# A change to a kernel

A Trainium2 kernel in raw Bass for eight cores. Each change is traced through the code before it is run; then its result is given, and at the end why.

## The inputs

From the reference program:

~~~python
kernel_name = 'mk_seq_preln_d1_jaxref_2048_b43df5'
~~~

The reference program's inputs, by name, type and shape, before any split over the cores:

~~~text
L0_attn_x: float32 [4, 4096, 2048]
L0_attn_Wq: float32 [2048, 2048]
L0_attn_bq: float32 [2048]
L0_attn_Wk: float32 [2048, 2048]
L0_attn_bk: float32 [2048]
L0_attn_Wv: float32 [2048, 2048]
L0_attn_bv: float32 [2048]
L0_attn_Wo: float32 [2048, 2048]
L0_attn_bo: float32 [2048]
L0_ffn_w_gate: float32 [8192, 2048]
L0_ffn_w_up: float32 [8192, 2048]
L0_ffn_w_down: float32 [2048, 8192]
~~~

## The kernel

This version passes the check below. Parts that the changes do not touch are left out, as marked.

~~~python
import numpy as np
from contextlib import ExitStack
import concourse.bass as bass
import concourse.mybir as mybir
from concourse.bass_utils import run_bass_kernel_spmd
F32 = mybir.dt.float32
BF16 = mybir.dt.bfloat16
FP8 = mybir.dt.float8e4
I32 = mybir.dt.int32
AF = mybir.ActivationFunctionType
ALU = mybir.AluOpType
AX = mybir.AxisListType
D = 2048
S = 4096
NH = 16
DH = 128
DF = 8192
OWN = 2048
NIC = D // 128
NTB = OWN // 128
NW = OWN // 512
NT = S // 128
# ... lines 23 to 35 left out
RND = float(3 * 2 ** 22)
# ... lines 37 to 39 left out
class Serial:
    def __init__(self, eng, sem):
        self.eng, self.sem, self.n = eng, sem, 0
    def step(self, inst):
        inst.then_inc(self.sem, 1)
        self.n += 1
        return inst
    def settle(self):
        if self.n:
            self.eng.wait_ge(self.sem, self.n)
def build():
    nc = bass.Bass("TRN2", target_bir_lowering=False)
    st = ExitStack()
    def din(name, shape):
        return nc.dram_tensor(name, shape, F32, kind="ExternalInput")
# ... lines 55 to 59 left out
    d_bias = din("bias", [128, 4 * NH])
    d_bvb = din("bvb", [128, D])
# ... lines 62 to 65 left out
    d_pos = din("pos", [128, 160])
    d_qpos = din("qpos", [128, 128])
    d_jcol = din("jcol", [128, 4])
    d_ident = din("ident", [128, 128])
    d_out = nc.dram_tensor("out", [OWN, D], F32, kind="ExternalOutput")
    d_qT = nc.dram_tensor("qTd", [NH, 128, OWN], BF16)
    d_kT = nc.dram_tensor("kTd", [NH, 128, S], BF16)
    d_v = nc.dram_tensor("vd", [S, D], BF16)
    d_x1 = nc.dram_tensor("x1d", [OWN, D], F32)
    d_h = nc.dram_tensor("hd", [NW, DF // 512, 128, 2048], F32)
    d_wdt = nc.dram_tensor("wdtd", [4, 8, 128, 4096], FP8)
    def sem(name):
        return st.enter_context(nc.semaphore(name))
# ... lines 79 to 82 left out
    ps = nc.alloc_psum_tensor("ps", [128, 4096], F32)
    pb = [ps[:, i * 512:(i + 1) * 512] for i in range(8)]
    g_identf = const("g_identf", 0, [128, 128], F32)
    g_identb = const("g_identb", 512, [128, 128], BF16)
    g_onesb = const("g_onesb", 768, [128, 128], BF16)
    g_ones128 = const("g_ones128", 1024, [128, 128], F32)
# ... lines 89 to 91 left out
    g_swn, g_inv, g_rnd, g_nrnd = g_mean[:, 0:3], g_mean[:, 3:6], g_mean[:, 6:7], g_mean[:, 7:8]
    g_rec127 = const("g_rec127", 1728, [128, 1], F32)
    g_jcol = const("g_jcol", 1760, [128, 4], F32)
    g_bias = const("g_bias", 1792, [128, 4 * NH], F32)
# ... lines 96 to 102 left out
    bvb = rest("bvb", 49152, [128, D], F32)
# ... lines 104 to 109 left out
    qposb = rest("qposb", 70400, [128, 128], F32)
    c_pos = rest("c_pos", 73728, [128, 160], F32)
# ... lines 112 to 130 left out
    m_c = sem("m_c")
    m_id = sem("m_id")
    m_bv = sem("m_bv")
    m_x = [sem("m_x0"), sem("m_x1")]
    m_wv = [sem(f"m_wv{c}") for c in range(4)]
# ... lines 136 to 195 left out
    def half(name, off, shape, dt):
# ... lines 197 to 253 left out
    HEADS = [(slice(0, FIRST), nrm[:, 0:2 * NH].rearrange("p (a h) -> p a h", a=2)[:, :, 0:FIRST]),
             (slice(FIRST, NH), nrm[:, 0:2 * NH].rearrange("p (a h) -> p a h", a=2)[:, :, FIRST:NH])]
# ... lines 256 to 267 left out
    with nc.Block() as block:
        @block.sync
        def _(Y):
            def head_load(h):
# ... lines 272 to 281 left out
                    Y.wait_ge(t_pv, PER * (h - 1))
                for part in range(4):
                    src = d_v.ap()[part * 1024:(part + 1) * 1024, h * 128:(h + 1) * 128]
                    Y.dma_start(vb[sl][:, part * 1024:(part + 1) * 1024].rearrange("p (kb d) -> p kb d", kb=8),
# ... lines 286 to 298 stand in the diff
            for u in range(NU):
                h, w, key = UNITS[u]
                Y.wait_ge(v_ro, u + 1)
                dst = (d_kT if key else d_qT).ap()[h, :, w * 512:(w + 1) * 512]
                Y.dma_start(dst, ro[u % 4][:]).then_inc(m_ro[u % 4], 16)
# ... lines 304 to 326 left out
            for b in range(NTB):
# ... lines 328 to 330 left out
                if b >= 2:
                    Y.dma_start(d_x1.ap()[(b - 2) * 128:(b - 1) * 128, :], x1b[b % 2][:]).then_inc(m_x1[b % 2], 16)
            for b in (NTB - 2, NTB - 1):
                Y.wait_ge(v_x1, 4 * (b + 1))
                Y.dma_start(d_x1.ap()[b * 128:(b + 1) * 128, :], x1b[b % 2][:]).then_inc(m_x1[b % 2], 16)
            for i in range(2):
                Y.wait_ge(m_x1[i], 16 * (NTB // 2))
        @block.gpsimd
        def _(G):
# ... lines 340 to 394 left out
        def _(T):
# ... lines 396 to 403 left out
            for kind, i, c in SEQ:
                if kind == "T":
# ... lines 406 to 409 left out
                    for ic in range(NIC):
                        tr = T.transpose(pb[ic // 8].bitcast(BF16)[:, (ic % 8) * 128:(ic % 8 + 1) * 128],
# ... lines 412 to 421 left out
                for ic in range(NIC):
                    at = ((i // 4) * NIC + ic) * 512 + (i % 4) * 128
                    mm = T.matmul(pb[2 + n % 6], xT[:, at:at + 128], wv[c][:, ic * 512:(ic + 1) * 512],
# ... lines 425 to 427 left out
            for u in range(NU):
# ... lines 429 to 438 left out
                for ic in range(NIC):
                    at = (w * NIC + ic) * 512
                    mm = T.matmul(pb[2 + u % 4], wh[g % 3][:, ic * 128:(ic + 1) * 128], xT[:, at:at + 512],
# ... lines 442 to 447 left out
            def score(i):
# ... lines 449 to 457 left out
                for other in range(2):
                    at = (16 * other + j) * 128
                    mm = T.matmul(pb[2 * (i % 2) + other][:, c0:512], kb[sl][:, at:at + 128],
                                  qb[sl][:, t * 512 + c0:(t + 1) * 512], start=True, stop=True)
                mm.then_inc(t_qk, 1)
            def value(i):
# ... lines 464 to 475 left out
                for other in range(2):
                    at = (16 * other + j) * 128
                    E = Eb[i % NE][:, 512 * other + c0:512 * (other + 1)]
                    T.matmul(pb[4 + b % 2][:, c0:512], vb[sl][:, at:at + 128], E, start=(j == 0 and other == 0),
                             stop=(last and other == 1))
                    mm = T.matmul(pb[6 + b % 2][:, c0:512], g_onesb[:], E, start=(j == 0 and other == 0),
                                  stop=(last and other == 1))
                mm.then_inc(t_pv, 1)
            def transposes(b):
# ... lines 485 to 488 left out
                for ic in range(NIC):
                    tr = T.transpose(pb[6 + ic // 8].bitcast(BF16)[:, (ic % 8) * 128:(ic % 8 + 1) * 128],
# ... lines 491 to 499 left out
            T.matmul(pb[0][:, 0:3], g_ones128[:], tot[:], start=True, stop=True).then_inc(t_tot, 1)
            T.wait_ge(v_ctx, 4 * NH)
            T.wait_ge(m_wo, 64)
            for b in range(NTB):
                for c in range(4):
# ... lines 505 to 509 left out
                    for h in range(NH):
                        at = ((b // 4) * NIC + h) * 512 + (b % 4) * 128
                        mm = T.matmul(pb[u % 6], ctxT[:, at:at + 128], Wo[:, h * D + c * 512:h * D + (c + 1) * 512],
                                      start=(h == 0), stop=(h == NH - 1))
                    mm.then_inc(t_o, 1)
                    if c == 0 and b >= 2:
                        transposes(b - 2)
            transposes(NTB - 2)
            transposes(NTB - 1)
        @block.scalar
        def _(A):
            own = Serial(A, a_own0)
            def bounds(part):
                cols, both = HEADS[part]
# ... lines 524 to 526 left out
                A.activation(nrm[:, 2 * NH:3 * NH][:, cols], nrm[:, 2 * NH:3 * NH][:, cols], AF.Exp, bias=0.0,
                             scale=0.5).then_inc(a_bnd, 1)
            def norm(i):
                A.wait_ge(v_stat, i + 1)
                own.step(A.activation(lnr[:, i:i + 1], lnr[:, i:i + 1], AF.Ln))
                own.settle()
                A.activation(lnr[:, i:i + 1], lnr[:, i:i + 1], AF.Exp, bias=0.0, scale=-0.5).then_inc(a_rstd, 1)
                A.wait_ge(v_shift, i + 1)
                if i >= 2:
                    A.wait_ge(t_tr, i - 1)
                A.activation(xn[i % 2][:], xb[i % 2][:], AF.Identity, bias=lnsh[:, i:i + 1],
                             scale=lnr[:, i:i + 1]).then_inc(a_norm, 1)
# ... lines 539 to 550 stand in the diff
            A.activation(r_S[:], c_w2[:], AF.Sin).then_inc(a_sin, 1)
            A.wait_ge(v_arg, 2)
            A.activation(r_C[:], c_w2[:], AF.Sin).then_inc(a_sin, 1)
            for u in range(NU):
                h, w, key = UNITS[u]
                at = (3 if key else 1) * NH + h
# ... lines 557 to 561 left out
                src = pb[2 + u % 4]
                A.activation(qs[u % 2][0:64, :], src[64:128, :], AF.Identity, bias=g_bias[0:64, at:at + 1])
                A.activation(qs[u % 2][64:128, :], src[0:64, :], AF.Identity, bias=g_bias[64:128, at:at + 1]).then_inc(a_sw, 1)
# ... lines 565 to 570 left out
            own = Serial(A, a_own3)
            def sums(b):
                A.wait_ge(v_x1, 4 * b + 4)
                own.settle()
                own.step(A.activation(dump[:], x1b[b % 2][:], AF.Identity, accum_out=sw[0][:, b:b + 1]))
                own.settle()
                A.activation(dump[:], x1b[b % 2][:], AF.Square, accum_out=sw[1][:, b:b + 1]).then_inc(a_sum, 1)
                A.wait_ge(a_sum, b + 1)
            def centre(b):
                A.wait_ge(v_var, b + 1)
                own.step(A.activation(sw[3][:, b:b + 1], sw[3][:, b:b + 1], AF.Ln))
                own.settle()
# ... lines 583 to 591 left out
            def evict(b):
                A.wait_ge(t_xi, b + 1)
                at = (b // 4) * NIC * 512
                dst = ctxT[:, at:at + 8 * 512].rearrange("p (c t) -> p c t", c=8)[:, :, (b % 4) * 128:(b % 4 + 1) * 128]
# ... lines 596 to 598 left out
            for i, (h, t, j) in enumerate(PAIRS):
# ... lines 600 to 603 left out
                src = ps[:, 1024 * (i % 2):1024 * (i % 2 + 1)]
# ... lines 605 to 615 left out
        def _(V):
# ... lines 617 to 629 left out
            def stats(i):
                e = i % 2
                V.wait_ge(m_x[e], 16 * (i // 2 + 1))
                own.settle()
                for s in range(4):
                    own.step(V.bn_stats(ln6[e][:, 6 * s:6 * s + 6], xb[e][:, s * 512:(s + 1) * 512]))
                own.settle()
                own.step(V.bn_aggr(lnmv[:, 2 * i:2 * i + 2], ln6[e][:]))
                own.settle()
                V.tensor_scalar(lnr[:, i:i + 1], lnmv[:, 2 * i + 1:2 * i + 2], 1e-5, None, ALU.add).then_inc(v_stat, 1)
            def shift(i):
                V.wait_ge(a_rstd, i + 1)
                V.scalar_tensor_tensor(lnsh[:, i:i + 1], lnmv[:, 2 * i:2 * i + 1], -1.0, lnr[:, i:i + 1], ALU.mult,
                                       ALU.mult).then_inc(v_shift, 1)
# ... lines 644 to 694 left out
            def table(b):
                o, at = b // 16, (b % 16) * 128
# ... lines 697 to 704 left out
            def chain(s):
                if s == 0:
                    freq()
                elif s < 5:
                    angle(s - 1, True, False)
                elif s == 5:
                    V.wait_ge(a_sin, 1)
                    angle(0, False, True)
                elif s < 9:
# ... lines 714 to 718 left out
            def value_out(n, c):
                V.wait_ge(t_v, n + 1)
                if n == 0:
                    V.wait_ge(m_bv, 16)
                if n >= 4:
                    V.wait_ge(m_vs[n % 4], 16 * (n // 4))
                V.tensor_tensor(vs[n % 4][:], pb[2 + n % 6], bvb[:, c * 512:(c + 1) * 512], ALU.add).then_inc(v_v, 1)
            def bounds(part):
                cols, both = HEADS[part]
                per_head = g_nmax[:].rearrange("p (h k) -> p h k", h=NH)[:, cols, :]
                nk, nq, half_log = nrm[:, 0:NH][:, cols], nrm[:, NH:2 * NH][:, cols], nrm[:, 2 * NH:3 * NH][:, cols]
                V.wait_ge(v_nm, LASTM[part])
                own.step(V.tensor_reduce(nk, per_head[:, :, 0:8], AX.X, ALU.max))
                own.settle()
                V.tensor_reduce(nq, per_head[:, :, 8:12], AX.X, ALU.max).then_inc(v_bnd, 1)
                V.wait_ge(a_bnd, 2 * part + 1)
                V.tensor_tensor(half_log, nk, nq, ALU.add).then_inc(v_bnd, 1)
                V.wait_ge(a_bnd, 2 * part + 2)
                V.tensor_scalar(g_negB[:, cols], half_log, -SCALE, None, ALU.mult).then_inc(v_negB, 1)
            def norm_max(u):
                V.wait_ge(t_nm, u + 1)
                V.tensor_reduce(g_nmax[:, column(u):column(u) + 1], pb[6 + u % 2], AX.X, ALU.max).then_inc(v_nm, 1)
            stats(0)
            shift(0)
# ... lines 743 to 755 stand in the diff
                    chain(n - 66)
                if 96 <= n < 112:
                    table(n - 80)
                n += 1
            for u in range(NU):
                h, w, key = UNITS[u]
                e, o, at = u % 2, w // 4, (w % 4) * 512
                V.wait_ge(a_sw, u + 1)
                bc = (2 if key else 0) * NH + h
                V.scalar_tensor_tensor(t1[e][:], pb[2 + u % 4], g_bias[:, bc:bc + 1], tabC[o][:, at:at + 512], ALU.add,
                                       ALU.mult).then_inc(v_t1, 1)
                V.tensor_tensor(qs[e][:], qs[e][:], tabS[o][:, at:at + 512], ALU.mult).then_inc(v_t2, 1)
# ... lines 768 to 776 left out
                V.tensor_tensor(ro[u % 4][:], t1[e][:], qs[e][:], ALU.add).then_inc(v_ro, 1)
# ... lines 778 to 781 left out
            own = Serial(V, v_own3)
            def mask(i):
                b, c0 = 4 * PAIRS[i][0] + PAIRS[i][1], first_col(i)
                V.wait_ge(a_exp, i + 1)
                E = columns(Eb[i % NE][:], c0, 128)
                V.tensor_tensor(E, E, g_masks[:].rearrange("p (a q) -> p a q", a=2), ALU.mult).then_inc(v_mask, 1)
            def invert(b, part):
# ... lines 789 to 791 left out
                sl = slice(256 * part, 256 * part + 256)
                V.reciprocal(rec[b % 2][:, sl], pb[6 + b % 2][:, sl]).then_inc(v_rec, 1)
            def context(b):
                at = ((b % 4) * NIC + b // 4) * 512
# ... lines 796 to 834 left out
            def evict(b):
                V.wait_ge(t_xi, b + 1)
                at = ((b // 4) * NIC + 8) * 512
                dst = ctxT[:, at:at + 8 * 512].rearrange("p (c t) -> p c t", c=8)[:, :, (b % 4) * 128:(b % 4 + 1) * 128]
# ... lines 839 to 885 left out
    NQ = 2 * (DF // 256)
    def place(name, off, shape, dt):
        return nc.alloc_sbuf_tensor_at(name, shape, dt, offset=XBASE + off)
    hacc = place("hacc", 199136, [128, OWN], F32)
    diag = [place(f"diag{i}", 207328 + 512 * i, [128, 128], F32) for i in range(2)]
    colg = place("colg", 208352, [128, NTB], F32)
    colu = place("colu", 208416, [128, NTB], F32)
    with nc.Block() as block:
# ... lines 894 to 899 left out
        sg = [place(f"sg{i}", 184320 + 2048 * i, [128, 512], F32) for i in range(3)]
        hb = [place(f"hb{i}", 190464 + 2048 * i, [128, 512], F32) for i in range(4)]
        m_wf = [sem(f"m_wf{i}") for i in range(3)]
        m_wds = [sem("m_wds0"), sem("m_wds1")]
        m_h = [sem(f"m_h{i}") for i in range(4)]
# ... lines 905 to 911 left out
        a_tern = sem("a_tern")
        v_cmb = sem("v_cmb")
        v_xs = sem("v_xs")
        t_m = sem("t_m")
        a_cp = sem("a_cp")
        v_s = sem("v_s")
        v_p = sem("v_p")
# ... lines 919 to 922 left out
        v_max = sem("v_max")
        PROD = [(5, "B11", "c"), (6, "B22", "d"), (4, "s1", "a"), (3, "s4", "c"), (0, "s3", "d"), (2, "s7", "c"),
                (1, "s6", "d")]
        COMB = [(5, 1, 3, ALU.add), (6, 0, 2, ALU.add), (4, 0, 3, ALU.add), (2, 2, 3, ALU.subtract),
# ... lines 927 to 929 left out
        def tokens(p, name):
            base = 2 * p * 8192
            at = {"B11": 0, "s4": 4096, "s3": 8192, "B22": 12288}
            if name in at:
                return ctxT[:, base + at[name]:base + at[name] + 4096]
            return xs[p][("s1", "s6", "s7").index(name)][:]
        def comb_index(q, m, k):
            return 2 * k + m if q == 0 else 10 * q + 5 * m + k
        def quad_jobs(i):
# ... lines 939 to 944 stand in the diff
            FIRSTJ.append(len(JOBS))
            JOBS += quad_jobs(i)
        NJOB = len(JOBS)
        def jobs_of(i):
            return list(range(FIRSTJ[i], FIRSTJ[i] + len(quad_jobs(i))))
        @block.gpsimd
        def _(G):
            G.memset(hacc[:], 0.0).then_inc(g_ones, 1)
        @block.sync
        def _(Y):
            def load(j):
                if j >= NJOB:
                    return
                m, q, k = JOBS[j]
                if j >= 3:
                    Y.wait_ge(a_tern, j - 2)
# ... lines 961 to 965 left out
            def done(j):
                m, ti, k = JOBS[j]
                if m == 2:
                    Y.wait_ge(a_tern, j + 1)
                    for c in range(4):
                        Y.dma_start(d_wdt.ap()[c, ti // 8, :, (ti % 8) * 512:(ti % 8 + 1) * 512],
                                    wdb[ti % 2][:, c * 512:(c + 1) * 512]).then_inc(m_wds[ti % 2], 16)
                load(j + 3)
            def store(i, n):
                f, w = 2 * (i // 2) + KIND[n][0], 2 * (i % 2) + KIND[n][1]
                if n < 2:
                    Y.wait_ge(v_p, 10 * i + 4 + 2 * n)
                else:
                    Y.wait_ge(v_h, 2 * i + n - 1)
                Y.dma_start(d_h.ap()[w, f // 4, :, (f % 4) * 512:(f % 4 + 1) * 512], hb[n][:]).then_inc(m_h[n], 16)
            for j in range(3):
# ... lines 982 to 991 stand in the diff
                store(i, 1)
                for j in jobs[2:3]:
                    done(j)
                store(i, 2)
            store(NQ - 1, 3)
            for n in range(4):
# ... lines 998 to 1003 stand in the diff
                return pb[4 + m] if name == "c" else pb[2 * m + i % 2] if name == "d" else pb[6 + m]
            def ready(i, b, m):
                q, p = i // 2, i % 2
                at = PROD[b][0]
                if p == 0:
                    for k in range(5):
                        if COMB[k][0] == at:
                            T.wait_ge(v_cmb, comb_index(q, m, k) + 1)
                if q == 0 and b >= 2:
                    T.wait_ge(v_xs, 5 * p + (0, 0, 1, 3, 5, 2, 4)[b])
                if b == 0:
                    if i >= 1:
                        T.wait_ge(v_p, 10 * (i - 1) + 7 + m)
                elif b == 1:
                    if i >= 2:
                        T.wait_ge(v_p, 10 * (i - 2) + 9 + m)
                elif b == 2:
                    if i >= 1:
                        T.wait_ge(v_p, 10 * (i - 1) + 1 + m)
                    else:
                        T.wait_ge(v_cg, NW)
                elif b in (3, 4):
                    if b == 3:
                        T.wait_ge(a_cp, 2 * i + 1 + m)
                    else:
# ... lines 1029 to 1034 stand in the diff
                        T.wait_ge(v_diag, b + 1)
                        T.matmul(pb[CGB[b // 4]][:, (b % 4) * 128:(b % 4 + 1) * 128], g_ones128[:], diag[b % 2][:],
                                 start=True, stop=True).then_inc(t_rows, 1)
                for b, (at, name, bk) in enumerate(PROD):
                    for m in range(2):
                        ready(i, b, m)
                        W, x = Wp[m][i // 2 % 2], tokens(i % 2, name)
                        for ic in range(8):
                            mm = T.matmul(bank(i, m, bk), W[:, 1024 * at + 128 * ic:1024 * at + 128 * (ic + 1)],
# ... lines 1044 to 1049 stand in the diff
                return pb[4 + m] if name == "c" else pb[2 * m + i % 2]
            def copy(i, m):
                A.wait_ge(t_m, 14 * i + m + 1)
                if i:
                    A.wait_ge(v_p, 10 * (i - 1) + 9 + m)
# ... lines 1055 to 1059 left out
            def ternary(j):
                m, q, k = JOBS[j]
                A.wait_ge(v_clip, j + 1)
                if m == 2:
                    if q >= 2:
                        A.wait_ge(m_wds[q % 2], 64 * (q // 2))
                    dst = wdb[q % 2][:]
                else:
                    if q >= 2:
                        A.wait_ge(t_m, 28 * (q - 1))
                    dst = Wp[m][q % 2][:, 2048 * k:2048 * (k + 1)]
                A.activation(dst, wfb[j % 3][:], AF.Identity, bias=g_nrnd, saturate=False).then_inc(a_tern, 1)
            def silu(i, n):
                o = 4 * i + n
                if n < 2:
                    A.wait_ge(v_p, 10 * i + (3 if n == 0 else 5))
# ... lines 1076 to 1078 left out
            def magnitude(i, n):
                o = 4 * i + n
                if n < 2:
                    A.wait_ge(v_p, 10 * i + 4 + 2 * n)
# ... lines 1083 to 1090 left out
            for i in range(NQ):
# ... lines 1092 to 1110 left out
                    rounding(j)
                magnitude(i, 1)
                silu(i, 2)
                for j in jobs[2:3]:
                    ternary(j)
# ... lines 1116 to 1121 stand in the diff
            def clip(j):
                V.wait_ge(a_rnd, j + 1)
                V.tensor_scalar(wfb[j % 3][:], wfb[j % 3][:], RND - 1.0, RND + 1.0, ALU.max, ALU.min).then_inc(v_clip, 1)
            def combine(q, m, k):
                dst, x, y, op = COMB[k]
                W = Wp[m][q % 2]
                to, one, two = [W[:, 1024 * n:1024 * n + 1024] for n in (dst, x, y)]
                n = comb_index(q, m, k)
                if k == 0:
                    V.wait_ge(a_tern, 1 + max(j for j in range(NJOB) if JOBS[j][:2] == (m, q)))
                    if q >= 2:
                        V.wait_ge(t_m, 28 * (q - 1))
# ... lines 1134 to 1136 left out
            def rest_sum(i, m):
                V.wait_ge(t_m, 14 * i + 3 + m)
                V.wait_ge(a_cp, 2 * i + 1 + m)
                V.tensor_tensor(Ta[m][:], bank(i, m, "d"), Ta[m][:], ALU.add).then_inc(v_s, 1)
            def token_sum(p, part):
                dst, x, y, op = [("s1", "B11", "B22", ALU.add), ("s7", "s4", "B22", ALU.add),
                                 ("s4", "s4", "B11", ALU.subtract), ("s6", "B11", "s3", ALU.add),
                                 ("s3", "s3", "B22", ALU.subtract)][part]
                if part in (2, 4):
                    V.wait_ge(v_xs, 5 * p + part)
                V.tensor_tensor(tokens(p, dst), tokens(p, x), tokens(p, y), op).then_inc(v_xs, 1)
            def bank(i, m, name):
                return pb[4 + m] if name == "c" else pb[2 * m + i % 2] if name == "d" else pb[6 + m]
            def left(i, m):
                V.wait_ge(t_m, 14 * i + 5 + m)
                V.wait_ge(v_s, 2 * i + m + 1)
                V.tensor_tensor(Ta[m][:], bank(i, m, "a"), Ta[m][:], ALU.subtract).then_inc(v_p, 1)
            def gate_out(i, n):
                o, w = 4 * i + n, 2 * (i % 2) + KIND[n][1]
                V.wait_ge(t_m, 14 * i + (7 if n == 0 else 9))
                if o >= 3:
                    V.wait_ge(v_max, o - 2)
                V.tensor_tensor(sg[o % 3][:], bank(i, 0, "cd"[n]), Cg[:, w * 512:(w + 1) * 512],
                                ALU.mult).then_inc(v_p, 1)
            def up_out(i, n):
                o = 4 * i + n
                V.wait_ge(t_m, 14 * i + (8 if n == 0 else 10))
                V.wait_ge(a_silu, o + 1)
                if i:
                    V.wait_ge(m_h[n], 16 * i)
                    V.wait_ge(a_abs, 4 * (i - 1) + n + 1)
                V.tensor_tensor(hb[n][:], bank(i, 1, "cd"[n]), sg[o % 3][:], ALU.mult).then_inc(v_p, 1)
            def last_out(i, n, m):
                o = 4 * i + n
                V.wait_ge(t_m, 14 * i + (11 if n == 2 else 13) + m)
                V.wait_ge(v_p, 10 * i + 1 + m)
                if m == 0:
                    if o >= 3:
                        V.wait_ge(v_max, o - 2)
                    dst = sg[o % 3][:]
                else:
                    if i:
                        V.wait_ge(m_h[n], 16 * i)
                        V.wait_ge(a_abs, 4 * (i - 1) + n + 1)
                    dst = hb[n][:]
                V.tensor_tensor(dst, bank(i, m, "cd"[n - 2]), Ta[m][:], ALU.add).then_inc(v_p, 1)
            def gate_scale(i, n):
                o, w = 4 * i + n, 2 * (i % 2) + KIND[n][1]
                V.wait_ge(v_p, 10 * i + (7 if n == 2 else 9))
                V.tensor_tensor(sg[o % 3][:], sg[o % 3][:], Cg[:, w * 512:(w + 1) * 512], ALU.mult).then_inc(v_tg, 1)
            def product(i, n):
                o = 4 * i + n
                V.wait_ge(a_silu, o + 1)
                V.wait_ge(v_p, 10 * i + (8 if n == 2 else 10))
                V.tensor_tensor(hb[n][:], hb[n][:], sg[o % 3][:], ALU.mult).then_inc(v_h, 1)
            def row_max(i, n):
                o, w = 4 * i + n, 2 * (i % 2) + KIND[n][1]
                V.wait_ge(a_abs, o + 1)
                if o:
                    V.wait_ge(v_max, o)
                else:
# ... lines 1198 to 1203 stand in the diff
            for b in range(NTB):
                if b >= 2:
                    V.wait_ge(t_rows, b - 1)
                V.tensor_scalar(diag[b % 2][:], g_identf[:], colg[:, b:b + 1], None, ALU.mult).then_inc(v_diag, 1)
            V.wait_ge(t_rows, NTB)
            for w in range(NW):
                V.tensor_copy(Cg[:, w * 512:(w + 1) * 512], pb[CGB[w]]).then_inc(v_cg, 1)
            V.wait_ge(v_cg, NW)
# ... lines 1212 to 1217 left out
            for i in range(NQ):
                jobs, q = jobs_of(i), i // 2 + 1
                more = q < NQ // 2
# ... lines 1221 to 1230 left out
                rest_sum(i, 1)
                for j in jobs[0:1]:
                    clip(j)
                left(i, 0)
# ... lines 1235 to 1240 stand in the diff
                gate_out(i, 0)
                if more and i % 2:
                    combine(q, 1, 0)
                up_out(i, 0)
# ... lines 1245 to 1259 left out
                row_max(i, 1)
                last_out(i, 2, 1)
                if more and i % 2:
                    combine(q, 1, 4)
# ... lines 1264 to 1427 stand in the diff
                    else:
                        V.wait_ge(t_wl, 8 * (grp + 1))
                    V.wait_ge(m_xo[tb], 16 * (grp + 1))
                    if grp:
                        V.wait_ge(m_o[tb], 16 * grp)
                    V.scalar_tensor_tensor(outb[tb][:], pb[base + tb], cd[:, w * 4 + tb:w * 4 + tb + 1], x1in[tb][:],
                                           ALU.mult, ALU.add).then_inc(v_out, 1)
    st.close()
    return nc
def own_index(par):
    return np.concatenate([np.arange(128 * (2 * i + par), 128 * (2 * i + par) + 128) for i in range(NTB)])
def host_inputs(inputs):
# ... lines 1440 to 1452 left out
        own = vec(name).reshape(NH, 128)[:, perm].T
        return [own, np.roll(own, 64, axis=0)]
    row = np.arange(128, dtype=np.float32)
    freq = np.tile(np.arange(64, dtype=np.float32), 2)
    sign = np.repeat(np.array([-1.0, 1.0], np.float32), 64)
    shared = dict(
# ... lines 1459 to 1461 left out
        bvb=np.ascontiguousarray(np.broadcast_to(vec("L0_attn_bv"), (128, D))),
        bob=np.ascontiguousarray(np.broadcast_to(vec("L0_attn_bo"), (128, D))),
# ... lines 1464 to 1485 left out
~~~

## The check

Each version is built for the chip and then run in the instruction-level simulator with its race detector on. The run must end, and the outputs must be finite and agree with the reference within bounds. A version can fail by a data race, a semaphore race, a deadlock, NaN or inf, wrong values, a read of memory that it has not written, or a refusal by the build. The simulator fills memory that was never written with NaN and refuses most reads of bytes that still belong to an earlier tile.

## Change 1, to the kernel above

~~~diff
--- before.py
+++ after.py
@@ -286,13 +286,14 @@
                                 src.rearrange("(kb p) d -> p kb d", p=128)).then_inc(m_v[sl], 16)
             Y.dma_start(xb[0][:], d_xkv.ap()[0:128, :]).then_inc(m_x[0], 16)
             Y.dma_start(xb[1][:], d_xkv.ap()[128:256, :]).then_inc(m_x[1], 16)
-            Y.wait_ge(m_wv[0], 64)
-            Y.dma_start(bvb[:], d_bvb.ap()).then_inc(m_bv, 16)
-            for dst, src in [(g_jcol, d_jcol), (g_bias, d_bias), (c_pos, d_pos), (g_identf, d_ident), (qposb, d_qpos)]:
-                Y.dma_start(dst[:], src.ap()).then_inc(m_c, 16)
             for i in range(2, NT):
                 Y.wait_ge(a_norm, i - 1)
                 Y.dma_start(xb[i % 2][:], d_xkv.ap()[i * 128:(i + 1) * 128, :]).then_inc(m_x[i % 2], 16)
+                if i == 2:
+                    Y.dma_start(bvb[:], d_bvb.ap()).then_inc(m_bv, 16)
+                if i == 12:
+                    for dst, src in [(g_jcol, d_jcol), (g_bias, d_bias), (c_pos, d_pos), (g_identf, d_ident), (qposb, d_qpos)]:
+                        Y.dma_start(dst[:], src.ap()).then_inc(m_c, 16)
             Y.wait_ge(t_v, NVU)
             for k in range(2):
                 Y.dma_start(wa_t[k][:], wa_src(k)).then_inc(m_wa[k], 16)
@@ -539,12 +540,12 @@
             norm(0)
             for kind, i, c in SEQ:
                 if kind == "T":
-                    if i + 1 < NT:
-                        norm(i + 1)
                     A.wait_ge(t_tr, i + 1)
                     at = (i // 4) * NIC * 512
                     dst = xT[:, at:at + 8 * 512].rearrange("p (c t) -> p c t", c=8)[:, :, (i % 4) * 128:(i % 4 + 1) * 128]
                     A.activation(dst, pb[0].bitcast(BF16).rearrange("p (c t) -> p c t", c=8), AF.Identity).then_inc(a_tev, 1)
+                    if i + 1 < NT:
+                        norm(i + 1)
             A.wait_ge(m_c, 16 * 5)
             A.activation(r_f[:, 0:1], g_jcol[:, 0:1], AF.Exp, bias=0.0, scale=FREQ).then_inc(a_f, 1)
             A.wait_ge(v_arg, 1)
@@ -743,13 +744,16 @@
             n = 0
             for kind, i, c in SEQ:
                 if kind == "T":
-                    if i + 1 < NT:
+                    if 0 < i < NT - 1:
                         stats(i + 1)
-                        shift(i + 1)
                     V.wait_ge(t_tr, i + 1)
                     at = ((i // 4) * NIC + 8) * 512
                     dst = xT[:, at:at + 8 * 512].rearrange("p (c t) -> p c t", c=8)[:, :, (i % 4) * 128:(i % 4 + 1) * 128]
                     V.tensor_copy(dst, pb[1].bitcast(BF16).rearrange("p (c t) -> p c t", c=8)).then_inc(v_tev, 1)
+                    if i == 0:
+                        stats(1)
+                    if i + 1 < NT:
+                        shift(i + 1)
                     continue
                 value_out(n, c)
                 if 66 <= n < 66 + 25:
@@ -939,6 +943,33 @@
             q = i // 2 + 1
             first = [(0, q, 0), (0, q, 1), (1, q, 0)] if i % 2 == 0 else [(1, q, 1)]
             return (first if q < NQ // 2 else []) + ([(2, i - 1, 0), (2, i, 0)] if i % 2 else [])
+        hq = [place(f"hq{i}", 129024 * i, [128, 64 * 512], BF16) for i in range(2)]
+        hst = [place(f"hst{i}", (65536, 73728, 90112)[i], [128, 2048], F32) for i in range(3)]
+        wds = [place(f"wds{i}", 114688 + 4096 * i, [128, 8 * 512], FP8) for i in range(3)]
+        x1in = [place(f"x1i{i}", 98304 + 2048 * i, [128, 512], F32) for i in range(4)]
+        outb = [place(f"ob{i}", 106496 + 2048 * i, [128, 512], F32) for i in range(4)]
+        Fb = place("Fb", 81920, [128, OWN], F32)
+        hm = place("hm", 208480, [128, NTB], F32)
+        ha = place("ha", 208544, [128, NTB], F32)
+        hf = place("hf", 208608, [128, NTB], F32)
+        cd = place("cd", 208672, [128, NTB], F32)
+        dgd = diag + [place(f"dgd{i}", 126976 + 512 * i, [128, 128], F32) for i in range(4)]
+        t_hmax = sem("t_hmax")
+        v_hf = sem("v_hf")
+        v_dgd = sem("v_dgd")
+        t_fb = sem("t_fb")
+        v_fb = sem("v_fb")
+        m_hl = [sem(f"m_hl{i}") for i in range(3)]
+        v_scale = sem("v_scale")
+        v_hq = sem("v_hq")
+        m_wl = [sem(f"m_wl{i}") for i in range(3)]
+        t_wl = sem("t_wl")
+        t_out = sem("t_out")
+        m_xo = [sem(f"m_xo{i}") for i in range(4)]
+        v_out = sem("v_outd")
+        m_o = [sem(f"m_o{i}") for i in range(4)]
+        QG = [(w, g) for w in range(NW) for g in range(16)]
+        WL = [(w, c, k) for w in range(NW) for c in range(4) for k in range(8)]
         JOBS = [(0, 0, 0), (0, 0, 1), (1, 0, 0), (1, 0, 1)]
         FIRSTJ = []
         for i in range(NQ):
@@ -982,10 +1013,35 @@
                 load(j)
             for j in range(4):
                 done(j)
+            def load_h(k):
+                if k < len(QG):
+                    if k >= 3:
+                        Y.wait_ge(v_hq, k - 2)
+                    w, g = QG[k]
+                    Y.dma_start(hst[k % 3][:], d_h.ap()[w, g]).then_inc(m_hl[k % 3], 16)
+            def load_w(k):
+                if k < len(WL):
+                    if k >= 3:
+                        Y.wait_ge(t_wl, k - 2)
+                    w, c, kk = WL[k]
+                    Y.dma_start(wds[k % 3][:], d_wdt.ap()[c, kk]).then_inc(m_wl[k % 3], 16)
+            def first_loads():
+                Y.wait_ge(t_m, 14 * (NQ - 1))
+                Y.wait_ge(v_xs, 10)
+                for n in range(4):
+                    Y.wait_ge(m_h[n], 16 * 12)
+                for n in range(2):
+                    Y.wait_ge(m_wds[n], 64 * 12)
+                for k in range(2):
+                    load_h(k)
+                for k in range(3):
+                    load_w(k)
             for i in range(NQ):
                 jobs = jobs_of(i)
                 if i:
                     store(i - 1, 3)
+                if i == NQ - 1:
+                    first_loads()
                 for j in jobs[0:2]:
                     done(j)
                 store(i, 0)
@@ -998,6 +1054,23 @@
                 Y.wait_ge(m_h[n], 16 * NQ)
             for i in range(2):
                 Y.wait_ge(m_wds[i], 16 * 4 * 32)
+            Y.wait_ge(t_m, 14 * NQ)
+            for k in range(2, 17):
+                load_h(k)
+                if k % 2 and k >= 5:
+                    load_w((k + 1) // 2)
+            load_w(9)
+            load_h(17)
+            load_h(18)
+            load_w(10)
+            load_h(19)
+            for grp in range(1, 16):
+                for k in range(8):
+                    load_w(8 * grp + k + 3)
+                    if k % 2 == 1:
+                        load_h(16 + 4 * grp + k // 2)
+            for i in range(4):
+                Y.wait_ge(m_o[i], 16 * 16)
         @block.tensor
         def _(T):
             def bank(i, m, name):
@@ -1029,6 +1102,20 @@
                         T.wait_ge(v_s, 2 * i + 1 + m)
                 else:
                     T.wait_ge(v_p, 10 * i + (3 if b == 5 else 5) + m)
+            def maxima(half, banks):
+                T.wait_ge(v_max, 4 * (NQ - 1 + half))
+                if half == 0:
+                    T.wait_ge(v_p, 10 * (NQ - 1))
+                for x in range(2):
+                    for b in range(4):
+                        at = ((2 * half + x) * 4 + b) * 128
+                        tr = T.transpose(pb[banks[x]][:, b * 128:(b + 1) * 128], hacc[:, at:at + 128], g_identf[:])
+                    tr.then_inc(t_hmax, 1)
+            def row(first, dst):
+                for b in range(4):
+                    T.wait_ge(v_dgd, first + b + 1)
+                    T.matmul(dst[:, b * 128:(b + 1) * 128], g_ones128[:], dgd[(first + b) % 6][:], start=True,
+                             stop=True).then_inc(t_fb, 1)
             for i in range(NQ):
                 if i == 0:
                     for b in range(NTB):
@@ -1044,6 +1131,42 @@
                                           x[:, 512 * ic:512 * (ic + 1)], start=(b < 3 and ic == 0), stop=(ic == 7),
                                           skip_group_check=(b >= 3))
                         mm.then_inc(t_m, 1)
+                    if i == NQ - 1 and b == 2:
+                        maxima(0, (0, 2))
+                    if i == NQ - 1 and b in (4, 5):
+                        row(4 * (b - 4), pb[2 * (b - 4)])
+            for grp in range(16):
+                w, c = grp // 4, grp % 4
+                base = ((grp + 1) % 2) * 4
+                if grp == 0:
+                    T.wait_ge(v_p, 10 * NQ - 2)
+                elif grp == 1:
+                    T.wait_ge(v_p, 10 * NQ)
+                    T.wait_ge(v_fb, 2)
+                else:
+                    T.wait_ge(v_out, 4 * (grp - 1))
+                if grp == 2:
+                    T.wait_ge(v_fb, 4)
+                for k in range(8):
+                    n = 8 * grp + k
+                    T.wait_ge(m_wl[n % 3], 16 * (n // 3 + 1))
+                    for c8 in range(8):
+                        f = k * 8 + c8
+                        if c == 0 and f % 4 == 0:
+                            T.wait_ge(v_hq, 16 * w + f // 4 + 1)
+                        for tb in range(4):
+                            mm = T.matmul(pb[base + tb], hq[w % 2][:, f * 512 + tb * 128:f * 512 + (tb + 1) * 128],
+                                          wds[n % 3][:, c8 * 512:(c8 + 1) * 512], start=(f == 0), stop=(f == 63))
+                            if k == 7 and c8 == 7 and tb < 3:
+                                mm.then_inc(t_out, 1)
+                    mm.then_inc(t_wl, 1)
+                    if grp == 1 and k == 3:
+                        T.wait_ge(v_out, 4)
+                        maxima(1, (4, 5))
+                    if grp == 1 and k == 5:
+                        row(8, pb[6])
+                    if grp == 1 and k == 6:
+                        row(12, pb[7])
         @block.scalar
         def _(A):
             def bank(i, m, name):
@@ -1116,6 +1239,23 @@
             silu(NQ - 1, 3)
             magnitude(NQ - 1, 2)
             magnitude(NQ - 1, 3)
+            def load_x(grp):
+                w, c = grp // 4, grp % 4
+                for tb in range(4):
+                    if grp:
+                        A.wait_ge(v_out, 4 * (grp - 1) + tb + 1)
+                    row = (w * 4 + tb) * 128
+                    A.dma_start(x1in[tb][:], d_x1.ap()[row:row + 128, c * 512:(c + 1) * 512]).then_inc(m_xo[tb], 16)
+            A.wait_ge(t_m, 14 * NQ)
+            load_x(0)
+            for grp in range(16):
+                w, c = grp // 4, grp % 4
+                for tb in range(4):
+                    A.wait_ge(v_out, 4 * grp + tb + 1)
+                    row = (w * 4 + tb) * 128
+                    A.dma_start(d_out.ap()[row:row + 128, c * 512:(c + 1) * 512], outb[tb][:]).then_inc(m_o[tb], 16)
+                if grp + 1 < 16:
+                    load_x(grp + 1)
         @block.vector
         def _(V):
             own = Serial(V, v_own4)
@@ -1198,6 +1338,44 @@
                     V.wait_ge(g_ones, 1)
                 ha = hacc[:, w * 512:(w + 1) * 512]
                 V.tensor_tensor(ha, ha, sg[o % 3][:], ALU.max).then_inc(v_max, 1)
+            def scales(half, banks):
+                cols = slice(8 * half, 8 * half + 8)
+                for x in range(2):
+                    V.wait_ge(t_hmax, 2 * half + x + 1)
+                    at = 8 * half + 4 * x
+                    own.step(V.tensor_reduce(hm[:, at:at + 4], pb[banks[x]].rearrange("p (b k) -> p b k", b=4), AX.X,
+                                             ALU.max))
+                own.settle()
+                own.step(V.tensor_tensor(ha[:, cols], hm[:, cols], colu[:, cols], ALU.mult))
+                own.settle()
+                own.step(V.tensor_scalar(ha[:, cols], ha[:, cols], 1e-5, None, ALU.max))
+                own.settle()
+                own.step(V.reciprocal(hf[:, cols], ha[:, cols]))
+                own.settle()
+                own.step(V.tensor_tensor(hf[:, cols], hf[:, cols], colu[:, cols], ALU.mult))
+                own.settle()
+                own.step(V.tensor_scalar(cd[:, cols], ha[:, cols], g_rec127[:], g_swn[:, 2:3], ALU.mult, ALU.mult))
+                V.tensor_scalar(hf[:, cols], hf[:, cols], 127.0, None, ALU.mult).then_inc(v_hf, 1)
+                V.wait_ge(v_hf, half + 1)
+            def diagonal(b):
+                if b >= 6:
+                    V.wait_ge(t_fb, b - 5)
+                V.tensor_scalar(dgd[b % 6][:], g_identf[:], hf[:, b:b + 1], None, ALU.mult).then_inc(v_dgd, 1)
+            def factors(w, src):
+                V.wait_ge(t_fb, 4 * w + 4)
+                V.tensor_copy(Fb[:, w * 512:(w + 1) * 512], src).then_inc(v_fb, 1)
+            def quantise(k):
+                w, g = QG[k]
+                V.wait_ge(m_hl[k % 3], 16 * (k // 3 + 1))
+                V.wait_ge(v_fb, w + 1)
+                hv = hst[k % 3][:].rearrange("p (a t) -> p a t", a=4)
+                fb = Fb[:, w * 512:(w + 1) * 512].unsqueeze(1).broadcast_to([128, 4, 512])
+                V.tensor_tensor(hv, hv, fb, ALU.mult).then_inc(v_scale, 1)
+                V.wait_ge(v_scale, k + 1)
+                if w >= 2 and g == 0:
+                    V.wait_ge(t_wl, 32 * (w - 1))
+                V.tensor_scalar(hq[w % 2][:, g * 2048:(g + 1) * 2048], hst[k % 3][:], RND, -RND, ALU.add,
+                                ALU.add).then_inc(v_hq, 1)
             own.step(V.tensor_scalar(colg[:], g_sxinv[:], g_swn[:, 0:1], None, ALU.mult))
             own.step(V.tensor_scalar(colu[:], g_sxinv[:], g_swn[:, 1:2], None, ALU.mult))
             own.settle()
@@ -1235,6 +1413,10 @@
                 for j in jobs[1:2]:
                     clip(j)
                 left(i, 1)
+                if i == NQ - 1:
+                    scales(0, (0, 2))
+                    for b in range(6):
+                        diagonal(b)
                 if i == 0:
                     token_sum(1, 0)
                     token_sum(1, 1)
@@ -1264,164 +1446,43 @@
                 if i == 0:
                     token_sum(1, 3)
                     token_sum(1, 4)
+                if i == NQ - 1:
+                    diagonal(6)
+                    diagonal(7)
+                    factors(0, pb[0])
+                    quantise(0)
                 product(i, 2)
                 last_out(i, 3, 0)
                 gate_scale(i, 3)
                 last_out(i, 3, 1)
+                if i == NQ - 1:
+                    factors(1, pb[2])
+                    quantise(1)
                 if more and i % 2 == 0:
                     combine(q, 0, 0)
                     combine(q, 0, 1)
             product(NQ - 1, 3)
             row_max(NQ - 1, 2)
             row_max(NQ - 1, 3)
-    with nc.Block() as block:
-        hq = [place(f"hq{i}", 0 + 65536 * i, [128, 64 * 512], BF16) for i in range(2)]
-        hst = [place(f"hst{i}", 131072 + 8192 * i, [128, 2048], F32) for i in range(3)]
-        wds = [place(f"wds{i}", 155648 + 4096 * i, [128, 8 * 512], FP8) for i in range(3)]
-        x1in = [place(f"x1i{i}", 167936 + 2048 * i, [128, 512], F32) for i in range(4)]
-        outb = [place(f"ob{i}", 176128 + 2048 * i, [128, 512], F32) for i in range(4)]
-        Fb = place("Fb", 184320, [128, OWN], F32)
-        hm = place("hm", 208480, [128, NTB], F32)
-        ha = place("ha", 208544, [128, NTB], F32)
-        hf = place("hf", 208608, [128, NTB], F32)
-        cd = place("cd", 208672, [128, NTB], F32)
-        t_hmax = sem("t_hmax")
-        v_own5 = sem("v_own5")
-        v_hf = sem("v_hf")
-        v_dgd = sem("v_dgd")
-        t_fb = sem("t_fb")
-        v_fb = sem("v_fb")
-        m_hl = [sem(f"m_hl{i}") for i in range(3)]
-        v_scale = sem("v_scale")
-        v_hq = sem("v_hq")
-        m_wl = [sem(f"m_wl{i}") for i in range(3)]
-        t_wl = sem("t_wl")
-        t_out = sem("t_out")
-        m_xo = [sem(f"m_xo{i}") for i in range(4)]
-        v_out = sem("v_outd")
-        m_o = [sem(f"m_o{i}") for i in range(4)]
-        QG = [(w, g) for w in range(NW) for g in range(16)]
-        WL = [(w, c, k) for w in range(NW) for c in range(4) for k in range(8)]
-        @block.sync
-        def _(Y):
-            def load_h(k):
-                if k < len(QG):
-                    if k >= 3:
-                        Y.wait_ge(v_hq, k - 2)
-                    w, g = QG[k]
-                    Y.dma_start(hst[k % 3][:], d_h.ap()[w, g]).then_inc(m_hl[k % 3], 16)
-            def load_w(k):
-                if k < len(WL):
-                    if k >= 3:
-                        Y.wait_ge(t_wl, k - 2)
-                    w, c, kk = WL[k]
-                    Y.dma_start(wds[k % 3][:], d_wdt.ap()[c, kk]).then_inc(m_wl[k % 3], 16)
-            for k in range(3):
-                load_h(k)
-                load_w(k)
-            for k in range(3, 16):
-                load_h(k)
-            for grp in range(16):
-                for k in range(8):
-                    load_w(8 * grp + k + 3)
-                    if k % 2 == 1:
-                        load_h(16 + 4 * grp + k // 2)
-            for i in range(4):
-                Y.wait_ge(m_o[i], 16 * 16)
-        @block.tensor
-        def _(T):
-            for w in range(NW):
-                for b in range(4):
-                    at = (w * 4 + b) * 128
-                    tr = T.transpose(pb[w][:, b * 128:(b + 1) * 128], hacc[:, at:at + 128], g_identf[:])
-                tr.then_inc(t_hmax, 1)
-            for b in range(NTB):
-                T.wait_ge(v_dgd, b + 1)
-                T.matmul(pb[4 + b // 4][:, (b % 4) * 128:(b % 4 + 1) * 128], g_ones128[:], diag[b % 2][:], start=True,
-                         stop=True).then_inc(t_fb, 1)
-            T.wait_ge(v_fb, NW)
+            V.wait_ge(t_m, 14 * NQ)
+            for k in range(2, 16):
+                quantise(k)
+            V.wait_ge(a_tern, NJOB)
+            for n in range(4):
+                V.wait_ge(m_h[n], 16 * NQ)
+            for n in range(2):
+                V.wait_ge(m_wds[n], 64 * 32)
             for grp in range(16):
                 w, c = grp // 4, grp % 4
-                base = (grp % 2) * 4
-                if grp >= 2:
-                    T.wait_ge(v_out, 4 * (grp - 1))
-                for k in range(8):
-                    n = 8 * grp + k
-                    T.wait_ge(m_wl[n % 3], 16 * (n // 3 + 1))
-                    for c8 in range(8):
-                        f = k * 8 + c8
-                        if c == 0 and f % 4 == 0:
-                            T.wait_ge(v_hq, 16 * w + f // 4 + 1)
-                        for tb in range(4):
-                            mm = T.matmul(pb[base + tb], hq[w % 2][:, f * 512 + tb * 128:f * 512 + (tb + 1) * 128],
-                                          wds[n % 3][:, c8 * 512:(c8 + 1) * 512], start=(f == 0), stop=(f == 63))
-                            if k == 7 and c8 == 7 and tb < 3:
-                                mm.then_inc(t_out, 1)
-                    mm.then_inc(t_wl, 1)
-        @block.scalar
-        def _(A):
-            def load_x(grp):
-                w, c = grp // 4, grp % 4
-                for tb in range(4):
-                    if grp:
-                        A.wait_ge(v_out, 4 * (grp - 1) + tb + 1)
-                    row = (w * 4 + tb) * 128
-                    A.dma_start(x1in[tb][:], d_x1.ap()[row:row + 128, c * 512:(c + 1) * 512]).then_inc(m_xo[tb], 16)
-            load_x(0)
-            for grp in range(16):
-                w, c = grp // 4, grp % 4
-                for tb in range(4):
-                    A.wait_ge(v_out, 4 * grp + tb + 1)
-                    row = (w * 4 + tb) * 128
-                    A.dma_start(d_out.ap()[row:row + 128, c * 512:(c + 1) * 512], outb[tb][:]).then_inc(m_o[tb], 16)
-                if grp + 1 < 16:
-                    load_x(grp + 1)
-        @block.vector
-        def _(V):
-            own = Serial(V, v_own5)
-            def quantise(k):
-                w, g = QG[k]
-                V.wait_ge(m_hl[k % 3], 16 * (k // 3 + 1))
-                hv = hst[k % 3][:].rearrange("p (a t) -> p a t", a=4)
-                fb = Fb[:, w * 512:(w + 1) * 512].unsqueeze(1).broadcast_to([128, 4, 512])
-                V.tensor_tensor(hv, hv, fb, ALU.mult).then_inc(v_scale, 1)
-                V.wait_ge(v_scale, k + 1)
-                if w >= 2 and g == 0:
-                    V.wait_ge(t_wl, 32 * (w - 1))
-                V.tensor_scalar(hq[w % 2][:, g * 2048:(g + 1) * 2048], hst[k % 3][:], RND, -RND, ALU.add,
-                                ALU.add).then_inc(v_hq, 1)
-            for w in range(NW):
-                V.wait_ge(t_hmax, w + 1)
-                own.step(V.tensor_reduce(hm[:, w * 4:(w + 1) * 4], pb[w].rearrange("p (b k) -> p b k", b=4), AX.X,
-                                         ALU.max))
-            own.settle()
-            own.step(V.tensor_tensor(ha[:], hm[:], colu[:], ALU.mult))
-            own.settle()
-            own.step(V.tensor_scalar(ha[:], ha[:], 1e-5, None, ALU.max))
-            own.settle()
-            own.step(V.reciprocal(hf[:], ha[:]))
-            own.settle()
-            own.step(V.tensor_tensor(hf[:], hf[:], colu[:], ALU.mult))
-            own.settle()
-            own.step(V.tensor_scalar(cd[:], ha[:], g_rec127[:], g_swn[:, 2:3], ALU.mult, ALU.mult))
-            V.tensor_scalar(hf[:], hf[:], 127.0, None, ALU.mult).then_inc(v_hf, 1)
-            V.wait_ge(v_hf, 1)
-            for b in range(NTB):
-                if b >= 2:
-                    V.wait_ge(t_fb, b - 1)
-                V.tensor_scalar(diag[b % 2][:], g_identf[:], hf[:, b:b + 1], None, ALU.mult).then_inc(v_dgd, 1)
-            V.wait_ge(t_fb, NTB)
-            for w in range(NW):
-                V.tensor_copy(Fb[:, w * 512:(w + 1) * 512], pb[4 + w]).then_inc(v_fb, 1)
-            V.wait_ge(v_fb, NW)
-            own.settle()
-            for k in range(16):
-                quantise(k)
-            for grp in range(16):
-                w, c = grp // 4, grp % 4
-                base = (grp % 2) * 4
+                base = ((grp + 1) % 2) * 4
                 for k in range(16 + 4 * grp, min(20 + 4 * grp, len(QG))):
                     quantise(k)
+                if grp == 1:
+                    scales(1, (4, 5))
+                    for b in range(8, 16):
+                        diagonal(b)
+                    for x in range(2):
+                        factors(2 + x, pb[6 + x])
                 for tb in range(4):
                     if tb < 3:
                         V.wait_ge(t_out, 3 * grp + tb + 1)
~~~

### Trace

1. The hunks in order.
 - Sync, block 1: the `bvb` load moves to trip i = 2 and the five `m_c` loads to i = 12; the wait on `m_wv[0]` goes.
 - Scalar: eviction of `pb[0]` now precedes `norm(i + 1)`.
 - Vector: `stats(i + 1)` runs before the `t_tr` wait, `shift(i + 1)` after the `pb[1]` copy.
 - The third block's tensors and semaphores (but `v_own5`) move into the second, most of the tensors at new offsets.
 - Sync: `first_loads` at i = NQ-1, then a new load order.
 - Tensor: `maxima`, `row`, and the 16 groups with the banks swapped.
 - Scalar: `load_x` and output stores after `t_m` 14*NQ.
 - Vector: `scales`, `diagonal`, `factors`, `quantise` enter the last quad; grp 1 gets `scales(1, (4, 5))`.

2. Can the later `m_c` loads starve the chain at n = 66? With four column blocks per tile, 66 value units need at least 17 tiles transposed, while the i = 12 load waits only for `a_norm` 11. `bvb` needs `a_norm` 1, which `norm(0)` gives before any value unit. Both close.

3. Does the new norm order form a cycle? At T 0, Scalar evicts after `t_tr` 1, then `norm(1)` waits for `v_stat` 2. Vector copies `pb[1]`, runs `stats(1)`, and `shift(1)` waits for `a_rstd` 2, which Scalar gives before it waits for `v_shift` 2. At i = 15 `stats(16)` precedes the copy and `shift(16)` follows. At i = 30 `stats(31)` and `shift(31)` run; at i = 31 neither does. No cycle.

4. Space. `hq0` covers bytes 0 to 65536, `hst0` and `hst1` reach 81920, `Fb` 90112, `hst2` 98304, `x1in` 106496, `outb` 114688, `wds` 126976, the extra `dgd` tiles 129024, and `hq1` 194560. `hq1` therefore covers `sg` (184320 to 190464) and `hb[0]`, `hb[1]`. Vector waits for `a_tern` NJOB, `m_h` 16*NQ and `m_wds` 64*32 before `quantise(16)`, its first write there. What block 2 keeps from 65536 to 184320 is placed in left-out lines, so those overlaps cannot be settled from the print; the waits on `t_m` 14*(NQ-1) and 14*NQ fit a parity-wise reuse.

5. Last quad, i = 63 (NQ = 64). `maxima(0, (0, 2))` waits for `v_max` 252 and `v_p` 630. The "d" banks of i = 63 are `pb[1]` and `pb[3]`, so 0 and 2 are free once quad 62 has been read. `row(0, pb[0])` after b = 4 needs `v_dgd` 4, and six diagonals follow `scales(0)`. `row(4, pb[2])` after b = 5 needs `v_dgd` 8. `diagonal(7)` stands after `last_out(i, 2, 1)`, which needs `t_m` 14*63+12, given by b = 5 with m = 1, issued before that row. This chain moves, granted that `row_max(62, 3)` runs before `scales(0)`; its line is left out.

6. Early loads. `load_h(0)` and `load_h(1)` read f up to 7, hence quads up to 7; 12 stores per `m_h` semaphore suffice. `load_w` 0 to 2 reads ti up to 23, and 64*12 on each `m_wds` is exactly 12 per parity. Closed.

7. Group 0. Sync issues `load_h` 2 to 16 with `load_w` 3 to 8 between. `load_w(3)` waits for `t_wl` 1, which needs `v_hq` 2, already given in the last quad. `load_w(8)` waits for `t_wl` 6, hence `v_hq` 12, and `load_h` 15 is already issued. Then `load_w(9)`, `load_h(17)`, `load_h(18)`, `load_w(10)` (`t_wl` 8), `load_h(19)` (`v_hq` 17). Vector can run `quantise` 16 to 19 and the four outputs of grp 0, so `v_out` reaches 4. Banks 4 to 7 are free by `v_p` 638.

8. Group 1 on Sync, from `load_w(8 * grp + k + 3)` with `Y.wait_ge(t_wl, k - 2)` inside, whose k is the load's number:
 - loop trip 0: `load_w(11)` waits for `t_wl` 9;
 - trip 1: `load_w(12)` waits for 10, then `load_h(20)`;
 - trip 3: `load_w(14)` waits for 12, then `load_h(21)`;
 - trip 5: `load_w(16)` waits for 14, then `load_h(22)`;
 - trip 6: `load_w(17)` waits for 15;
 - trip 7: `load_w(18)` waits for 16, then `load_h(23)`.
 So `load_h(23)` is issued only after `t_wl` 16, the end of all eight blocks of grp 1.

9. Group 1 on Tensor. Its blocks are n = 8 to 15. At k = 3 `maxima(1, (4, 5))` waits for `v_out` 4 and `v_max` 256, both reached. After k = 5 (n = 13) `t_wl` stands at 14. Then `row(8, pb[6])` executes `T.wait_ge(v_dgd, first + b + 1)` with first = 8 and b = 0: it waits for 9. `t_wl` 15 and 16 come only from the later trips k = 6 and 7.

10. Group 1 on Vector. `v_dgd` stands at 8 after `diagonal(7)`; the ninth increment is `diagonal(8)`. Before it the loop runs `quantise(k)` for k in range(20, 24), then `scales(1, (4, 5))`. `quantise(23)` waits for `m_hl[2]` at 16 * (23 // 3 + 1) = 128. Loads on `m_hl[2]` are 2, 5, 8, 11, 14, 17, 20 and 23: eight, so 128 needs load 23 itself, and the seven earlier give 112.

11. Can something break the ring? Vector at `quantise(23)` waits for `load_h(23)`. Sync stands at `load_w(17)`, which waits for `t_wl` 15. Tensor at `row(8)` waits for `v_dgd` 9, which Vector gives after `quantise(23)`. No other instruction increments `t_wl`, `v_dgd` or `m_hl[2]`, and each queue issues in its written order. In the block that was removed, the diagonals came before all groups, so no such wait stood inside a group. The ring closes on every schedule.

12. Remaining places. Scalar's `load_x(1)` and stores depend on `v_out` and stay in step. `row(12, pb[7])` after k = 6 would wait in the same way. The unseen weight offsets are only a possible fault. The certain fault is the ring in grp 1 among Sync (`t_wl` 15), Tensor (`v_dgd` 9) and Vector (`m_hl[2]` 128). The forecast is a run that stops there with three engines waiting on one another.

Verdict before the run: it deadlocks (chance of passing: 4 in 100).

### Result

The version deadlocked.

~~~text
DeadlockException: Deadlock detected!
simulate(): machine quiescent with 5 timeline(s) still parked — deadlock:
  Core 0: DVE waits for SP, SP waits for PE, PE waits for DVE.
  Core 0: DVE is stuck at I-46735 (EventSemaphore, just before kernel.py:1373): m_hl2 (Sem224) is 112 and must be >= 128. SP I-25514 (DMACopy, kernel.py:1021) would add 16, but comes 5 instructions after I-25509, where SP is stuck; 13 more instructions would add to it.
  Core 0: SP is stuck at I-25509 (EventSemaphore, just before kernel.py:1027): t_wl (Sem230) is 14 and must be >= 15. PE I-34806 (Matmult, kernel.py:1158) would add 1, but comes 40 instructions after I-34766, where PE is stuck; 113 more instructions would add to it.
  Core 0: PE is stuck at I-34766 (EventSemaphore, just before kernel.py:1117): v_dgd (Sem219) is 8 and must be >= 9. DVE I-46757 (TensorScalarPtr, kernel.py:1363) would add 1, but comes 22 instructions after I-46735, where DVE is stuck; 7 more instructions would add to it.
  Core 0: PL is stuck at I-47232 (EventSemaphore, just after kernel.py:983): barrier_Pool_Activation_PE_DVE_SP_gather (Sem96) is 0 and must be >= 4. ACT I-47223 (Drain, just after kernel.py:1256) would add 1, but comes 233 instructions after I-40986, where ACT is stuck; 3 more instructions would add to it.
  Core 0: ACT is stuck at I-40986 (EventSemaphore, just before kernel.py:1256): v_outd (Sem236) is 4 and must be >= 5. DVE I-46779 (TensorScalarPtr, kernel.py:1494) would add 1, but comes 44 instructions after I-46735, where DVE is stuck; 59 more instructions would add to it.
~~~

## Trying a fix

Step 11 of the trace found this ring: DVE at `quantise(23)` (`m_hl2` 112 of 128), SP at `load_w(17)` (`t_wl` 14 of 15), PE at `row(8, pb[6])` (`v_dgd` 8 of 9). Vector must run `scales`, `diagonal` and `factors` first, which also serves `row(12, pb[7])`.

~~~diff
--- before.py
+++ after.py
@@ -1476,6 +1476,4 @@
                 w, c = grp // 4, grp % 4
                 base = ((grp + 1) % 2) * 4
-                for k in range(16 + 4 * grp, min(20 + 4 * grp, len(QG))):
-                    quantise(k)
                 if grp == 1:
                     scales(1, (4, 5))
@@ -1484,4 +1482,6 @@
                     for x in range(2):
                         factors(2 + x, pb[6 + x])
+                for k in range(16 + 4 * grp, min(20 + 4 * grp, len(QG))):
+                    quantise(k)
                 for tb in range(4):
                     if tb < 3:
~~~

`v_hq` is 20 after group 0, enough for `load_h(20)` to `load_h(22)`, so Sync reaches `load_w(17)` without group 1's `quantise`. The diagonals then need only `t_hmax` 4 and `t_fb` up to 10, and both rows finish. `t_wl` 16 releases `load_h(23)`, whose `v_hq` 21 comes from `quantise(20)`. No tile, bank or count changes. The remaining risk is a race or overlap that the deadlock hid, resting on placements in left-out lines. Chance of passing: 83 in 100.

The patched version passed the check.

The pass confirms that the ring is broken and that no race it hid shows in the check; the patched version was not run on a chip. The patch cures the fault and keeps the merged blocks. "Vector must run `scales`, `diagonal` and `factors` first" is too broad: `scales` and the diagonals need only precede `quantise(23)`, since load 22 follows `load_w(16)`, which waits for `t_wl` 14. The two factor copies need not precede it: Tensor waits for `v_fb` 4 only at group 2. The overlap of `quantise(20)` and `quantise(21)` with Tensor's trips before `row(8, pb[6])` is given up.

## Why change 1 failed

The deciding rule comes from the code: a wait must not need an increment queued behind it, directly or through other engines. Before the change, all the diagonals and factor copies stood ahead of the first group, so a load held back to a group's end could hold up no matmul of that group. A chip would hang too: the waits are in the program itself, and the Trainium skill's page on debugging hangs lists unsatisfiable semaphore waits as a usual cause.

The trace in hindsight. Steps 8 to 11 decided it, and their three waits all match the message.

Step 11 is too broad in "No other instruction increments `t_wl`, `v_dgd` or `m_hl[2]`": the message counts 113, 7 and 13 more beyond the one it names for each. All stand later on the queue that is stuck, so the ring holds.

Step 4 rested on left-out offsets, step 2 on the left-out `SEQ`, and step 5 on a left-out `row_max` line. The result shows `v_dgd` at 8 and `t_wl` at 14, so the last-quad chain of step 5 moved. The patched version keeps the placements of step 4, and its check reported no race there.

To carry over. When work that another engine awaits is moved into a pipelined loop, list for each engine the waits that stand before each increment at that trip. Then follow each awaited increment back through the queues, and check that none stands behind a wait that leads back to the start. Here the awaited load was queued behind a weight load that needed a later trip of the consumer waiting for the diagonals.
